# A change to a kernel

A Trainium2 kernel in raw Bass for eight cores. Each change is traced through the code before it is run; then its result is given, and at the end why.

## The inputs

From the reference program:

~~~python
kernel_name = 'mk_prb_d1_jaxref_1024_de68ec'
def setup_inputs(seed: int = 0):
    np.random.seed(seed)
    _w = jnp.asarray
    def _L0_attn_setup():
        import jax, jax.numpy as jnp
        import numpy as np
        DIM = 1024
        EPS = 1e-12
        def _rmsnorm(x, gamma):
            norm = jnp.sqrt(jnp.sum(x * x, axis=-1, keepdims=True))
            scale = jnp.asarray(np.sqrt(x.shape[-1]), x.dtype)
            return x / jnp.maximum(norm, EPS) * scale * gamma
        key = jax.random.key(seed)
        k1, k2, k3 = jax.random.split(key, 3)
        b, n, d = (2, 4096, DIM)
        x = jax.random.normal(k1, (b, n, d), dtype=jnp.float32)
        w_qkva = jax.random.normal(k2, (3 * d, d), dtype=jnp.float32) * (1.0 / np.sqrt(d))
        gamma = jnp.ones((d,), dtype=jnp.float32)
        return {'x': x, 'gamma': gamma, 'w_qkva': w_qkva}
    _L0_attn_in = _L0_attn_setup()
    def _L0_ffn_setup():
        import jax, jax.numpy as jnp
        import numpy as np
        LN_EPS = 1e-05
        def layernorm(x, g, b):
            mu = jnp.mean(x, axis=-1, keepdims=True)
            var = jnp.mean((x - mu) ** 2, axis=-1, keepdims=True)
            return (x - mu) * jax.lax.rsqrt(var + LN_EPS) * g + b
        def act_quant_fake(x):
            scale = 127.0 / jnp.clip(jnp.max(jnp.abs(x), axis=-1, keepdims=True), 1e-05)
            return jnp.clip(jnp.round(x * scale), -128.0, 127.0) / scale
        def weight_quant_fake(w):
            scale = 1.0 / jnp.clip(jnp.mean(jnp.abs(w)), 1e-05)
            return jnp.clip(jnp.round(w * scale), -1.0, 1.0) / scale
        def bitlinear(x, w, b):
            dqx = act_quant_fake(x)
            dqw = weight_quant_fake(w)
            return jnp.einsum('btd,hd->bth', dqx, dqw) + b
        key = jax.random.key(seed)
        ks = jax.random.split(key, 5)
        B, T, D, H = (8, 4096, 1024, 4096)
        return {'x': jax.random.normal(ks[0], (B, T, D), dtype=jnp.float32), 'ln1_g': jnp.ones((D,), jnp.float32), 'ln1_b': jnp.zeros((D,), jnp.float32), 'w1': jax.random.normal(ks[1], (H, D), dtype=jnp.float32) * (1.0 / np.sqrt(D)), 'b1': jax.random.normal(ks[2], (H,), dtype=jnp.float32) * 0.02, 'ln2_g': jnp.ones((H,), jnp.float32), 'ln2_b': jnp.zeros((H,), jnp.float32), 'w2': jax.random.normal(ks[3], (D, H), dtype=jnp.float32) * (1.0 / np.sqrt(H)), 'b2': jax.random.normal(ks[4], (D,), jnp.float32) * 0.02}
    _L0_ffn_in = _L0_ffn_setup()
    _d = {
        "L0_attn_x": _L0_attn_in["x"],
        "L0_attn_gamma": _L0_attn_in["gamma"],
        "L0_attn_w_qkva": _L0_attn_in["w_qkva"],
        "L0_ffn_ln1_g": _L0_ffn_in["ln1_g"],
        "L0_ffn_ln1_b": _L0_ffn_in["ln1_b"],
        "L0_ffn_w1": _L0_ffn_in["w1"],
        "L0_ffn_b1": _L0_ffn_in["b1"],
        "L0_ffn_ln2_g": _L0_ffn_in["ln2_g"],
        "L0_ffn_ln2_b": _L0_ffn_in["ln2_b"],
        "L0_ffn_w2": _L0_ffn_in["w2"],
        "L0_ffn_b2": _L0_ffn_in["b2"],
    }
    _x0 = _d["L0_attn_x"]
    _d["L0_attn_x"] = jax.random.normal(jax.random.fold_in(jax.random.key(seed), 1), (8, 4096, 1024), dtype=_x0.dtype)
    del _x0
    return _d
~~~

## The kernel

This version passes the check below. Parts that the changes do not touch are left out, as marked.

~~~python
import ml_dtypes
import numpy as np
from contextlib import ExitStack
import concourse.bass as bass
import concourse.mybir as mybir
from concourse.mybir import AluOpType as A, ActivationFunctionType as ACT
from concourse.bass_utils import run_bass_kernel_spmd
F32 = mybir.dt.float32
BF16 = mybir.dt.bfloat16
FP16 = mybir.dt.float16
FP8 = mybir.dt.float8e4
I32 = mybir.dt.int32
AX = mybir.AxisListType.X
N_CORES = 8
SEQ = 4096
D = 1024
H = 4096
NG = 8
NTL = 32
NSLOT = 64
MAGIC = 12582912.0
HALF = 1536.0
SEED = float(0x5F3759DF - 0x80000000)
GUARD = 1e-24 / 1024.0
NWQ = 24
NBUF = 16
def job(j):
# ... lines 28 to 46 left out
    m = q - 8
    return "round", 1, m, m if m < 8 else m % 4, 9 if m < 8 else 10 + (m - 8) // 4, 32 + q
def job_slot(j):
    if j < 32:
        return 7 + j * 13 // 32
    if j < 96:
        return 22 + (j - 32) * 24 // 64
    return 48 + (j - 96) * 15 // 32
SUM_SLOT = (20, 46)
NP = NTL // 2
KW = 12
ND = 3
LATE = 6
AHEAD = (3, 2, 2, 2, 2, 2)
STEPS = (1, 5, 6, 2, 7, 3, 4, 8)
STEPS_END = (1, 2, 5, 6, 7, 3, 4, 8)
def steps(P):
    return (2, 3, 4, 8) if P < ND else STEPS_END if P == NP - 1 else STEPS
def m2(P, step):
    return sum(len(steps(p)) for p in range(P)) + steps(P).index(step) + 1
def base(P):
    return 0 if P < 2 else (P - 1) % 2
def x_slot(n):
    return n if n < 4 else (n - 4) % 3
WQ_DVE = (0, 1, 3, 4, 6, 7, 9, 10, 12, 15, 16, 18, 21, 22)
WQ_ACT = (2, 5, 8, 11, 13, 14, 17, 19, 20, 23)
def build_program():
    nc = bass.Bass("TRN2", target_bir_lowering=False)
    x_h = nc.dram_tensor("x", [SEQ, D], F32, kind="ExternalInput").ap()
    wq_h = nc.dram_tensor("wq", [NWQ, 128, D], F32, kind="ExternalInput").ap()
    w1_h = nc.dram_tensor("w1", [32, 128, D], F32, kind="ExternalInput").ap()
    w2_h = nc.dram_tensor("w2", [32, 128, D], F32, kind="ExternalInput").ap()
    gam_h = nc.dram_tensor("gamma", [128, 8], F32, kind="ExternalInput").ap()
    b2_h = nc.dram_tensor("b2", [128, 8], F32, kind="ExternalInput").ap()
    g1_h = nc.dram_tensor("ln1g", [128, D], F32, kind="ExternalInput").ap()
    bl1_h = nc.dram_tensor("ln1b", [128, D], F32, kind="ExternalInput").ap()
    b1_h = nc.dram_tensor("b1", [4, D], F32, kind="ExternalInput").ap()
    g2_h = nc.dram_tensor("ln2g", [128, H], F32, kind="ExternalInput").ap()
    bl2_h = nc.dram_tensor("ln2b", [128, H], F32, kind="ExternalInput").ap()
    out_h = nc.dram_tensor("out", [SEQ, D], F32, kind="ExternalOutput").ap()
    at_h = nc.dram_tensor("at_scr", [D, SEQ], BF16, kind="Internal").ap()
    ident_h = nc.inline_tensor(np.eye(128, dtype=ml_dtypes.bfloat16), name="identc").ap()
    rows = lambda h, n: h[128 * n:128 * (n + 1), :]
    with ExitStack() as outer:
        SEM = lambda name: outer.enter_context(nc.semaphore(name))
        SB = lambda *aa: outer.enter_context(nc.sbuf_tensor(*aa))
# ... lines 93 to 133 left out
        s_qt = [SEM(f"s_qt{c}") for c in range(4)]
        s_m2 = SEM("s_m2")
        s_t1 = SEM("s_t1")
        s_t2 = SEM("s_t2")
        s_t3 = SEM("s_t3")
        s_t4 = SEM("s_t4")
        s_sum = SEM("s_sum")
        s_ab = SEM("s_ab")
        s_bc = SEM("s_bc")
        s_be = SEM("s_be")
        s_ea = SEM("s_ea")
        s_eb = SEM("s_eb")
        s_of11 = SEM("s_of11")
        s_of12 = SEM("s_of12")
        s_of21 = SEM("s_of21")
        s_of22 = SEM("s_of22")
        s_acc11 = SEM("s_acc11")
# ... lines 151 to 162 left out
        XB = SB("xb", [128, 3, D], F32)
        EAB = SB("eab", [128, D], F32)
        XS = [XB[:, 0, :], XB[:, 1, :], XB[:, 2, :], EAB[:, :]]
# ... lines 166 to 173 left out
        CST = SB("cst", [128, 3], F32)
        SW = SB("sw", [128, 4], F32)
        ST_MU = SB("st_mu", [128, 32], F32)
        ST_E = SB("st_e", [128, 32], F32)
# ... lines 178 to 180 left out
        TL = SB("tl", [128, 4], F32)
        GT = SB("gt", [128, 2, 2, 4], F32)
        TA = SB("ta", [128, 16], F32)
        ST_S2 = SB("st_s2", [128, 2], F32)
        ST_M2 = SB("st_m2", [128, 2], F32)
        VAR = SB("var", [128, 2], F32)
        RSD = SB("rsd", [128, 2], F32)
        EXPO = SB("expo", [128, 1], F32)
        ST_D2 = SB("st_d2", [128, 4], F32)
        def x_ready(e, n):
            if n < 4:
                e.wait_ge(s_xh[n], 16 * 9)
            else:
                e.wait_ge(s_xl[x_slot(n)], 16 * ((n - 4) // 3 + 1))
        def ln1_scales(v, n):
            x_ready(v, n)
            if n >= 1:
                v.wait_ge(s_r1, 2 * n)
            else:
                v.wait_ge(s_wsgn, 46)
            v.scalar_tensor_tensor(U1[:, :], XS[x_slot(n)], ST_MU[:, n:n + 1], G1[:, :],
                                   A.subtract, A.mult).then_inc(s_l1x, 1)
            v.drain()
            v.scalar_tensor_tensor(U1[:, :], U1[:, :], ST_E[:, n:n + 1], BL1[:, :], A.mult, A.add)
            v.drain()
            v.reduce_max(TL[:, 0:1], U1[:, :], axis=AX, apply_absolute_value=True)
            v.drain()
            v.tensor_scalar(ST_M1[:, n:n + 1], TL[:, 0:1], 1e-5, 1.0 / 127.0, A.max, A.mult)
            v.drain()
            v.reciprocal(ST_S1[:, n:n + 1], ST_M1[:, n:n + 1])
            v.drain().then_inc(s_vd, 1)
        def ln1_quant(v, n):
            r = n % 2
            v.wait_ge(s_r1, 2 * (n + 1))
            v.tensor_scalar(Q1H[:, r, :], Q1H[:, r, :], -HALF, None, A.add)
            v.drain().then_inc(s_q1, 1)
        def act_r1(sc, n):
            r = n % 2
            sc.wait_ge(s_vd, n + 1)
            if n >= 2:
                sc.wait_ge(s_xf[r], 16 * (n // 2))
            else:
                sc.wait_ge(s_tr, 31 + n)
            sc.activation(Q1H[:, r, :], U1[:, :], ACT.Identity, bias=CST[:, 2:3],
                          scale=ST_S1[:, n:n + 1]).then_inc(s_r1, 1)
            sc.activation(QX1[:, r, 1024:1152:32], ST_S1[:, n:n + 1].to_broadcast([128, 4]), ACT.Copy,
                          scale=SW[:, 0:1]).then_inc(s_r1, 1)
            sc.activation(ST_D1[:, n:n + 1], ST_M1[:, n:n + 1], ACT.Copy, scale=SW[:, 1:2]).then_inc(s_d1, 1)
        def sp_xf(sync, n):
            r = n % 2
            sync.wait_ge(s_q1, n + 1)
            if n >= 2:
                sync.wait_ge(s_m1, 4 * (n - 1))
            sync.dma_start_transpose(XF1[:, r, :, :], QX1[:, r, :]).then_inc(s_xf[r], 16)
        with ExitStack() as stA:
            S = lambda *aa: stA.enter_context(nc.sbuf_tensor(*aa))
            WST = S("wst", [128, 4, D], F32)
            WQT = S("wqt", [128, NWQ, 8, 128], BF16)
            XRF = S("xrf", [128, 2, 8, 512], BF16)
            AF = S("af", [128, 2, 512], F32)
            KS = S("ks", [128, 2, 512], F32)
            ATB = S("atb", [128, 2, 4, 512], BF16)
            U1B = S("u1b", [128, D], F32)
            IDENT = S("ident", [128, 128], BF16)
            ONES = S("ones", [128, 128], F32)
            GAM = S("gam", [128, 8], F32)
            B2C = S("b2c", [128, 8], F32)
            STATE = S("state", [128, 8], F32)
            BNS = S("bns", [128, 12], F32)
            MV = S("mv", [128, 4, 2], F32)
# ... lines 251 to 254 left out
            CA = S("ca", [128, 8], F32)
            CB = S("cb", [128, 8], F32)
            WS = S("ws", [128, 64], F32)
            WRED = S("wred", [128, 2], F32)
            SCR = S("scr", [128, 1], F32)
            PS = [stA.enter_context(nc.psum_tensor(f"pa{b}", [128, 512], F32)) for b in range(6)]
            PT = stA.enter_context(nc.psum_tensor("pt", [128, 2, D], BF16))
            PM = PS[2]
# ... lines 263 to 265 left out
                def wait_wq(K):
                    if K in WQ_DVE:
                        g.wait_ge(s_wqd, WQ_DVE.index(K) + 1)
                    else:
                        g.wait_ge(s_wqa, WQ_ACT.index(K) + 1)
                def load_w(h, c, b):
                    g.dma_start(buf[b], h[c, :, :]).then_inc(s_wl[b], 16)
# ... lines 273 to 284 left out
                def load_a(a):
                    if a < 8:
                        g.wait_ge(s_wsgn, a + 1)
                    else:
                        g.wait_ge(s_wabs, 32 + a - 8 + 1)
                    load_w(w2_h, a, a % 8)
# ... lines 291 to 312 left out
            def a_sync(sync):
                def load_x(m):
                    sync.dma_start(XS[m % 4], rows(x_h, m % NTL)).then_inc(s_xh[m % 4], 16)
                for m in range(4):
                    load_x(m)
# ... lines 318 to 320 left out
                def load_group(gr):
                    for m in range(4 * gr, 4 * gr + 4):
                        sync.wait_ge(s_xr, m - 3)
                        load_x(m)
                def at_store(f):
                    i, h = divmod(f, 2)
                    sync.wait_ge(s_atb, 4 * (f + 1))
                    sync.dma_start(
                        at_h[512 * h:512 * (h + 1), 512 * i:512 * (i + 1)].rearrange("(j p) t -> p j t", p=128),
                        ATB[:, f % 2, :, :]).then_inc(s_ats[f % 2], 16)
# ... lines 331 to 348 left out
                def stats_tile(m):
                    v.wait_ge(s_xh[m % 4], 16 * (m // 4 + 1))
                    v.bn_stats(BNS[:, 0:6], XS[m % 4][:, 0:512])
                    v.bn_stats(BNS[:, 6:12], XS[m % 4][:, 512:1024])
                    v.drain()
                    v.bn_aggr(MV[:, m % 4, :], BNS[:, :])
                    v.drain()
# ... lines 356 to 389 left out
                def norm(m):
                    gr, s = divmod(m, 4)
                    c = 4 * (gr % 2) + s
                    if m >= 2:
                        v.wait_ge(s_tr, m - 1)
                    v.tensor_scalar(QX1[:, m % 2, 0:1024], XS[m % 4], CA[:, c:c + 1], CB[:, c:c + 1],
                                    A.mult, A.add).then_inc(s_xr, 1)
                def wq_item(K):
                    b = K % 16
                    v.wait_ge(s_wl[b], 16 * (K // 16 + 1))
                    v.tensor_tensor(
                        WQT[:, K, :, :], buf[b].rearrange("p (c e) -> p c e", c=8),
                        GAM[:, :].unsqueeze(2).to_broadcast([128, 8, 128]), A.mult).then_inc(s_wqd, 1)
                def round_item(j):
                    kind, w, c, b, loads, o = job(j)
                    v.wait_ge(s_wl[b], 16 * loads)
                    v.tensor_scalar(buf[b], buf[b], SW[:, 2 * w:2 * w + 1], MAGIC, A.mult, A.add).then_inc(s_wrnd, 1)
                def mean_sum(w):
                    v.wait_ge(s_wabs, 32 * (w + 1))
                    v.reduce_sum(WRED[:, w:w + 1], WS[:, 32 * w:32 * (w + 1)], axis=AX).then_inc(s_wred, 1)
                def mean_scale(w):
                    v.wait_ge(s_mean, w + 1)
                    v.tensor_scalar(SW[:, 2 * w + 1:2 * w + 2], PM[:, w:w + 1], 1.0 / (4096.0 * 1024.0), 1e-5,
                                    A.mult, A.max).then_inc(s_msc, 1)
                    v.drain()
                    v.reciprocal(SW[:, 2 * w:2 * w + 1], SW[:, 2 * w + 1:2 * w + 2])
                    v.drain()
# ... lines 417 to 484 left out
            def a_scalar(sc):
                sc.wait_ge(s_const, 1)
                sc.activation(SCR[:, :], CST[:, 0:1], ACT.Sigmoid)
                sc.wait_ge(s_kload, 48)
                def xr_out(m):
                    gr, s = divmod(m, 4)
                    sc.wait_ge(s_tr, m + 1)
                    sc.activation(XRF[:, gr % 2, :, 128 * s:128 * (s + 1)],
                                  PT[:, m % 2, :].rearrange("p (c e) -> p c e", c=8), ACT.Identity).then_inc(s_xe, 1)
                def atb(s):
                    j = s % 8
                    f = s // 4
                    sc.wait_ge(s_mul, s + 1)
                    if f >= 2:
                        sc.wait_ge(s_ats[f % 2], 16 * (f // 2))
                    sc.activation(ATB[:, f % 2, s % 4, :], AF[:, s % 2, :], ACT.Identity,
                                  bias=B2C[:, j:j + 1]).then_inc(s_atb, 1)
                def wq_act(K):
                    b = K % 16
                    sc.wait_ge(s_wl[b], 16 * (K // 16 + 1))
                    for c in range(8):
                        a = sc.activation(WQT[:, K, c, :], buf[b][:, 128 * c:128 * (c + 1)], ACT.Copy,
                                          scale=GAM[:, c:c + 1])
                    a.then_inc(s_wqa, 1)
                def sum_item(j):
                    kind, w, c, b, loads, o = job(j)
                    sc.wait_ge(s_wl[b], 16 * loads)
                    if o >= 2:
                        sc.wait_ge(s_wabs, o - 1)
                    sc.activation(XF1[:, o % 2, 0:8, :], buf[b].rearrange("p (c e) -> p c e", c=8), ACT.Abs, accum_out=WS[:, o:o + 1]).then_inc(s_wabs, 1)
                def sign_item(j):
                    kind, w, c, b, loads, o = job(j)
                    sc.wait_ge(s_wrnd, o + 1)
                    if w == 0:
                        dst = W1T[:, c // 4, 1024 * (c % 4):1024 * (c % 4 + 1)]
                    else:
                        dst = W2T[:, (c + 8) % 32, :]
                    sc.activation(dst, buf[b], ACT.Sign, bias=CST[:, 1:2], saturate=False).then_inc(s_wsgn, 1)
# ... lines 523 to 526 left out
                for s in range(NSLOT):
                    i, j = divmod(s, 8)
                    m0 = 4 * (i + 1)
                    if s == 7:
                        xr_out(m0)
                    sc.wait_ge(s_mma, s + 1)
                    if s >= 2:
                        sc.wait_ge(s_atb, s - 1)
                    sc.activation(AF[:, s % 2, :], PS[3 * (s % 2)][:, :], ACT.Sigmoid).then_inc(s_sig, 1)
                    second_turn = s == 7 or (1 <= i < NG - 1 and j == 6)
                    if second_turn:
                        xr_out(m0 + 1)
                    if s >= 1:
                        atb(s - 1)
                    if 1 <= i < NG - 1 and j == 5:
                        xr_out(m0)
                    if second_turn:
                        xr_out(m0 + 2)
                        xr_out(m0 + 3)
                    if s <= 5:
                        for K in WQ_ACT[2:]:
                            if K // 3 == s + (3 if K % 3 == 1 else 2):
                                wq_act(K)
# ... lines 550 to 559 left out
            def a_tensor(t):
                t.wait_ge(s_const, 1)
                t.wait_ge(s_kload, 48)
                def xr_t(m):
                    t.wait_ge(s_xr, m + 1)
                    if m >= 2:
                        t.wait_ge(s_xe, m - 1)
                    for c in range(8):
                        tr = t.transpose(PT[:, m % 2, 128 * c:128 * (c + 1)], QX1[:, m % 2, 128 * c:128 * (c + 1)],
                                         IDENT[:, :])
                    tr.then_inc(s_tr, 1)
                for m in range(4):
                    xr_t(m)
                for s in range(NSLOT):
                    i, j = divmod(s, 8)
                    m0 = 4 * (i + 1)
                    turn = {}
                    if s == 6:
                        turn = {2: (m0,)}
                    if s == 7:
                        turn = {0: (m0 + 1,), 1: (m0 + 2, m0 + 3)}
                    if 1 <= i < NG - 1 and j == 5:
                        turn = {0: (m0,), 2: (m0 + 1,)}
                    if 1 <= i < NG - 1 and j == 6:
                        turn = {0: (m0 + 2,), 1: (m0 + 3,)}
                    for w in range(2):
                        if s == SUM_SLOT[w] + 2:
                            t.wait_ge(s_wred, w + 1)
                            t.wait_ge(s_mul, s - 1)
                            t.matmul(PM[:, w:w + 1], ONES[:, :], WRED[:, w:w + 1],
                                     start=True, stop=True).then_inc(s_mean, 1)
# ... lines 591 to 609 left out
        with ExitStack() as stB:
            S = lambda *aa: stB.enter_context(nc.sbuf_tensor(*aa))
# ... lines 612 to 617 left out
            SQJ = S("sqj", [128, D], BF16)
            SUM = S("sum", [128, 3, KW, 128], FP16)
            ATL = S("atl", [128, D], BF16)
            QX2O = S("qx2o", [128, H], FP16)
            OF = S("of", [128, 512], F32)
            PP = [stB.enter_context(nc.psum_tensor(f"pp{b}", [128, 1024], F32)) for b in range(4)]
            EA = EAB[:, 0:512]
            EB = EAB[:, 512:1024]
# ... lines 626 to 641 left out
            def banks(P):
                u = 2 * base(P + 1)
                return PP[u][:, 0:512], PP[u][:, 512:1024], PP[u + 1][:, 0:512], PP[u + 1][:, 512:1024]
            def b_gpsimd(g):
                def stored(n):
                    s = x_slot(n)
                    g.wait_ge(s_xo[s], 16 if n < 4 else 16 * ((n - 4) // 3 + 2))
                def add_store(n):
                    s = x_slot(n)
                    x_ready(g, n)
                    g.wait_ge(s_l1x, n + 1)
                    g.wait_ge(s_atl, 16 * (n + 1))
                    if n >= 2:
                        g.wait_ge(s_p2, n - 1)
                    g.tensor_tensor(XS[s], XS[s], ATL[:, :], A.add).then_inc(s_add, 1)
                    g.wait_ge(s_add, n + 1)
                    g.dma_start(rows(out_h, n), XS[s]).then_inc(s_xo[s], 16)
                def next_x(n):
                    s = x_slot(n)
                    stored(n - 3 if n >= 7 else n - 4)
                    g.dma_start(XS[s], rows(x_h, n)).then_inc(s_xl[s], 16)
                def rsd(n):
                    r = n % 2
                    g.wait_ge(s_var, n + 1)
                    g.tensor_tensor(RSD[:, r:r + 1], VAR[:, r:r + 1], EXPO[:, :], A.pow).then_inc(s_pow, 1)
                def accumulate(n, half, ready, src, done):
                    P = n // 2
                    g.wait_ge(ready, P + 1)
                    stored(n)
                    g.dma_start(rows(out_h, n)[:, 512 * half:512 * (half + 1)], src, accum_op=A.add).then_inc(done, 16)
                g.wait_ge(s_mmq, NSLOT)
                g.dma_start(BL2[:, :], bl2_h[:, :]).then_inc(s_bl2, 16)
# ... lines 674 to 680 left out
                next_x(6)
                add_store(3)
                for P in range(NP):
                    a, b = 2 * P + 2, 2 * P + 3
                    if P < NP - 1:
                        rsd(a)
                        if a + 2 < NTL:
                            add_store(a + 2)
                        if a + 5 < NTL:
                            next_x(a + 5)
                        accumulate(2 * P, 0, s_of11, OF[:, :], s_acc11)
                        rsd(b)
                        if b + 2 < NTL:
                            add_store(b + 2)
                        accumulate(2 * P, 1, s_of12, EA, s_acc12)
                        if b + 5 < NTL:
                            next_x(b + 5)
                    else:
                        accumulate(2 * P, 0, s_of11, OF[:, :], s_acc11)
                        accumulate(2 * P, 1, s_of12, EA, s_acc12)
                    accumulate(2 * P + 1, 0, s_of21, OF[:, :], s_acc21)
                    accumulate(2 * P + 1, 1, s_of22, EB, s_acc22)
                g.wait_ge(s_acc11, 16 * NP)
                g.wait_ge(s_acc12, 16 * NP)
                g.wait_ge(s_acc21, 16 * NP)
                g.wait_ge(s_acc22, 16 * NP)
            def b_sync(sync):
                def load_at(n):
                    if n >= 1:
                        sync.wait_ge(s_add, n)
                    sync.dma_start_transpose(ATL[:, :], at_h[:, 128 * n:128 * (n + 1)]).then_inc(s_atl, 16)
                def sp_qx2(n):
                    P, t = divmod(n, 2)
                    for c in range(4):
                        sync.wait_ge(s_q2, 4 * n + c + 1)
                        if P >= 1:
                            if t == 0:
                                sync.wait_ge(s_m2, m2(P - 1, 3))
                            elif P <= ND:
                                sync.wait_ge(s_m2, m2(P - 1, 8))
                            else:
                                sync.wait_ge(s_m2, m2(P - 1, 7 if 8 * c + 8 <= KW else 4 if 8 * c + 8 <= 2 * KW else 8))
                        sync.dma_start_transpose(
                            QX2F[:, t, 8 * c:8 * (c + 1), :],
                            QX2O[:, 1024 * c:1024 * (c + 1)]).then_inc(s_qt[c], 16)
                for r in range(2):
                    sync.wait_ge(s_ats[r], 16 * NG)
                load_at(0)
                sp_xf(sync, 2)
# ... lines 730 to 744 left out
            def b_vector(v):
                def head(n):
                    r = n % 2
                    v.wait_ge(s_sq, 4 * (n + 1))
                    v.tensor_reduce(TA[:, 0:2], GT[:, r, :, :], axis=AX, op=A.add)
                    v.drain()
                    v.tensor_scalar(TA[:, 2:4], TA[:, 0:2], 1.0 / 4096.0, None, A.mult)
                    v.drain()
                    v.scalar_tensor_tensor(TA[:, 4:5], TA[:, 2:3], TA[:, 2:3], TA[:, 3:4], A.mult, A.subtract,
                                           reverse1=True)
                    v.drain()
                    v.tensor_scalar(VAR[:, r:r + 1], TA[:, 4:5], 0.0, 1e-5, A.max, A.add).then_inc(s_var, 1)
                def center(n):
                    if n == 0:
                        v.wait_ge(s_g2l, 16)
                        for h in range(2):
                            v.wait_ge(s_ats[h], 16 * NG)
                    for c in range(4):
                        e = slice(1024 * c, 1024 * (c + 1))
                        if n >= 1:
                            v.wait_ge(s_r2, 4 * (n - 1) + c + 1)
                        v.scalar_tensor_tensor(U2[:, e], H1[:, (4 * n + c) % 7, :], TA[:, 2:3], G2[:, e],
                                               A.subtract, A.mult).then_inc(s_h1f, 1)
                def affine(n):
                    r = n % 2
                    v.drain()
                    v.tensor_scalar(TA[:, 5:6], VAR[:, r:r + 1], 0.5, None, A.mult)
                    v.drain()
                    v.wait_ge(s_pow, n + 1)
                    v.scalar_tensor_tensor(TA[:, 6:7], RSD[:, r:r + 1], TA[:, 5:6], RSD[:, r:r + 1], A.mult, A.mult)
                    v.drain()
                    v.scalar_tensor_tensor(TA[:, 9:10], TA[:, 6:7], 1.5, RSD[:, r:r + 1], A.subtract, A.mult,
                                           reverse0=True)
                    v.drain()
                    if n == 0:
                        v.wait_ge(s_bl2, 16)
                    v.scalar_tensor_tensor(U2[:, :], U2[:, :], TA[:, 9:10], BL2[:, :], A.mult, A.add).then_inc(s_p2, 1)
                    v.drain()
                def scales(n):
                    r = n % 2
                    v.reduce_max(TA[:, 11:12], U2[:, :], axis=AX, apply_absolute_value=True)
                    v.drain()
                    if n >= 2:
                        v.wait_ge(s_d2, n - 1)
                    v.tensor_scalar(ST_M2[:, r:r + 1], TA[:, 11:12], 1e-5, 1.0 / 127.0, A.max, A.mult)
                    v.drain()
                    v.reciprocal(ST_S2[:, r:r + 1], ST_M2[:, r:r + 1])
                    v.drain().then_inc(s_vsc, 1)
                def quant2(n):
                    for c in range(4):
                        v.wait_ge(s_r2, 4 * n + c + 1)
                        v.tensor_scalar(QX2O[:, 1024 * c:1024 * (c + 1)], QX2O[:, 1024 * c:1024 * (c + 1)],
                                        -HALF, None, A.add).then_inc(s_q2, 1)
                def weight_sums(out, x, y, done):
                    for k in range(0, KW, 3):
                        v.tensor_tensor(out[:, k:k + 3, :], x[:, k:k + 3, :], y[:, k:k + 3, :],
                                        A.subtract, saturate=False).then_inc(done, 1)
                def sums(P):
                    for c in range((2 * KW + 7) // 8):
                        v.wait_ge(s_qt[c], 16 * (2 * P + 2))
                    if P > ND:
                        v.wait_ge(s_m2, m2(P - 1, 3))
                    v.tensor_tensor(S1, A21, A22, A.add).then_inc(s_sum, 1)
                    v.drain()
                    v.tensor_tensor(S2, S1, A11, A.subtract).then_inc(s_sum, 1)
                    v.tensor_tensor(S3, A11, A21, A.subtract).then_inc(s_sum, 1)
                    v.drain()
                    v.tensor_tensor(S4, A12, S2, A.subtract).then_inc(s_sum, 1)
                def out12(P):
                    v.wait_ge(s_m2, m2(P, 3))
                    v.wait_ge(s_d2, 2 * P + 1)
                    n = (2 * P) % 4
                    c = banks(P)[2]
                    v.wait_ge(s_ea, P - ND + 1)
                    v.scalar_tensor_tensor(EA, c, ST_D2[:, n:n + 1], EA, A.mult, A.add).then_inc(s_of12, 1)
                def out22(P):
                    v.wait_ge(s_m2, m2(P, 8))
                    v.wait_ge(s_d2, 2 * P + 2)
                    n = (2 * P + 1) % 4
                    e = banks(P)[3]
                    v.wait_ge(s_eb, P - ND + 1)
                    v.scalar_tensor_tensor(EB, e, ST_D2[:, n:n + 1], EB, A.mult, A.add).then_inc(s_of22, 1)
                ln1_scales(v, 2)
# ... lines 828 to 839 left out
                ln1_scales(v, 4)
                quant2(1)
                ln1_scales(v, 5)
                ln1_quant(v, 4)
                for P in range(NP):
                    a, b = 2 * P + 2, 2 * P + 3
                    if ND <= P < LATE or P == NP - 1:
                        sums(P)
                    if P == NP - 1:
                        out12(P)
                        out22(P)
                        break
                    head(a)
                    center(a)
                    if P >= LATE:
                        sums(P)
                    if b + 2 < NTL:
                        ln1_quant(v, b + 2)
                    affine(a)
                    scales(a)
                    if P == ND - 1:
                        weight_sums(T4, B21, T2, s_t4)
                    head(b)
                    center(b)
                    quant2(a)
                    affine(b)
                    if P >= ND:
                        out12(P)
                    scales(b)
                    if P >= ND:
                        out22(P)
                    if P == 0:
                        weight_sums(T1, B12, B11, s_t1)
                    if P == 1:
                        weight_sums(T2, B22, T1, s_t2)
                    if P == ND - 1:
                        v.wait_ge(s_m2, m2(P, 8))
                        weight_sums(T3, B22, B12, s_t3)
                    if a + 4 < NTL:
                        ln1_scales(v, a + 4)
                    quant2(b)
                    if b + 4 < NTL:
                        ln1_scales(v, b + 4)
                        ln1_quant(v, a + 4)
            def b_scalar(sc):
                def gelu(n, c):
                    r = n % 2
                    g = 4 * n + c
                    P, i = divmod(g, 8)
                    u = 2 * ((base(P) + i // 2) % 2) + i % 2
                    sc.wait_ge(s_m1, g + 1)
                    if c == 0:
                        sc.wait_ge(s_d1, n + 1)
                    if g >= 7:
                        sc.wait_ge(s_h1f, g - 6)
                    sc.activation(H1[:, g % 7, :], PP[u][:, :], ACT.Gelu,
                                  scale=ST_D1[:, n:n + 1], accum_out=GT[:, r, 0, c:c + 1]).then_inc(s_gel, 1)
                def square(n, c):
                    r = n % 2
                    o = 4 * n + c
                    sc.wait_ge(s_gel, o + 1)
                    if o >= 1:
                        sc.wait_ge(s_sq, o)
                    sc.activation(SQJ[:, :], H1[:, o % 7, :], ACT.Square,
                                  accum_out=GT[:, r, 1, c:c + 1]).then_inc(s_sq, 1)
                def first(n, c):
                    gelu(n, c)
                    square(n, c)
                def round2(n, c):
                    r = n % 2
                    sc.wait_ge(s_vsc, n + 1)
                    if n >= 1:
                        sc.wait_ge(s_qt[c], 16 * n)
                    if c == 1:
                        if n >= 4:
                            sc.wait_ge(s_of12, n // 2 - 1)
                            sc.wait_ge(s_of22, n // 2 - 1)
                        sc.activation(ST_D2[:, n % 4:n % 4 + 1], ST_M2[:, r:r + 1], ACT.Copy,
                                      scale=SW[:, 3:4]).then_inc(s_d2, 1)
                    sc.activation(QX2O[:, 1024 * c:1024 * (c + 1)], U2[:, 1024 * c:1024 * (c + 1)], ACT.Identity,
                                  bias=CST[:, 2:3], scale=ST_S2[:, r:r + 1]).then_inc(s_r2, 1)
                def seed_b(P):
                    a, b, c, e = banks(P)
                    sc.wait_ge(s_m2, m2(P, 1))
                    sc.activation(b, a, ACT.Copy).then_inc(s_ab, 1)
                def keep_e(P):
                    a, b, c, e = banks(P)
                    n = 2 * P
                    sc.wait_ge(s_m2, m2(P, 5))
                    sc.wait_ge(s_d2, n + 2)
                    sc.wait_ge(s_acc12, 16 * P)
                    sc.wait_ge(s_acc22, 16 * P)
                    sc.activation(EA, e, ACT.Copy, scale=ST_D2[:, n % 4:n % 4 + 1]).then_inc(s_ea, 1)
                    sc.activation(EB, e, ACT.Copy, scale=ST_D2[:, n % 4 + 1:n % 4 + 2]).then_inc(s_eb, 1)
                def seed_c(P):
                    a, b, c, e = banks(P)
                    sc.wait_ge(s_m2, m2(P, 6))
                    sc.activation(c, b, ACT.Copy).then_inc(s_bc, 1)
                def seed_e(P):
                    a, b, c, e = banks(P)
                    sc.wait_ge(s_m2, m2(P, 7))
                    sc.activation(e, b, ACT.Copy).then_inc(s_be, 1)
                def out11(P):
                    a, b, c, e = banks(P)
                    n = 2 * P
                    sc.wait_ge(s_m2, m2(P, 2))
                    sc.wait_ge(s_d2, n + 1)
                    if P >= 1:
                        sc.wait_ge(s_acc21, 16 * P)
                    sc.activation(OF[:, :], a, ACT.Copy, scale=ST_D2[:, n % 4:n % 4 + 1]).then_inc(s_of11, 1)
                def direct12(P):
                    a, b, c, e = banks(P)
                    n = 2 * P
                    sc.wait_ge(s_m2, m2(P, 3))
                    if P == 0:
                        sc.wait_ge(s_xo[3], 16)
                    else:
                        sc.wait_ge(s_acc12, 16 * P)
                    sc.activation(EA, c, ACT.Copy, scale=ST_D2[:, n % 4:n % 4 + 1]).then_inc(s_of12, 1)
                def direct22(P):
                    a, b, c, e = banks(P)
                    n = 2 * P
                    sc.wait_ge(s_m2, m2(P, 8))
                    sc.wait_ge(s_d2, n + 2)
                    if P >= 1:
                        sc.wait_ge(s_acc22, 16 * P)
                    sc.activation(EB, e, ACT.Copy, scale=ST_D2[:, n % 4 + 1:n % 4 + 2]).then_inc(s_of22, 1)
                def out21(P):
                    a, b, c, e = banks(P)
                    n = 2 * P
                    sc.wait_ge(s_m2, m2(P, 4))
                    sc.wait_ge(s_acc11, 16 * (P + 1))
                    sc.activation(OF[:, :], b, ACT.Copy, scale=ST_D2[:, n % 4 + 1:n % 4 + 2]).then_inc(s_of21, 1)
                sc.wait_ge(s_mmq, NSLOT)
                sc.wait_ge(s_atb, NSLOT)
# ... lines 975 to 981 left out
                for c in range(4):
                    first(1, c)
                first(2, 0)
                for c in range(4):
                    round2(0, c)
                first(2, 1)
                first(2, 2)
                first(2, 3)
                first(3, 0)
                round2(1, 0)
                round2(1, 1)
                first(3, 1)
                round2(1, 2)
                round2(1, 3)
                act_r1(sc, 4)
                first(3, 2)
                act_r1(sc, 5)
                first(3, 3)
                for P in range(NP):
                    n = 2 * P
                    if P == NP - 1:
                        seed_b(P)
                        out11(P)
                        keep_e(P)
                        seed_c(P)
                        seed_e(P)
                        out21(P)
                        break
                    if P < ND:
                        for c in range(4):
                            round2(n + 2, c)
                        out11(P)
                        direct12(P)
                        out21(P)
                        direct22(P)
                    else:
                        seed_b(P)
                        keep_e(P)
                        seed_c(P)
                        for c in range(4):
                            round2(n + 2, c)
                        out11(P)
                        seed_e(P)
                        out21(P)
                    ahead = AHEAD[P] if P < len(AHEAD) else 0
                    if n + 4 < NTL:
                        for c in range(ahead):
                            first(n + 4, c)
                    for c in range(4):
                        round2(n + 3, c)
                    if n + 6 < NTL:
                        act_r1(sc, n + 6)
                    if n + 4 < NTL:
                        for c in range(ahead, 4):
                            first(n + 4, c)
                        if n + 7 < NTL:
                            act_r1(sc, n + 7)
                        for c in range(4):
                            first(n + 5, c)
            def b_tensor(t):
                def first(P):
                    for r in range(2):
                        t.wait_ge(s_xf[r], 16 * (P + 1))
                        for q in range(4):
                            i = 4 * r + q
                            u = 2 * ((base(P) + i // 2) % 2) + i % 2
                            if i == 0:
                                if P == 0:
                                    t.wait_ge(s_wsgn, 32)
                                    t.wait_ge(s_g1l, 16 * 6)
                                    t.wait_ge(s_sig, NSLOT)
                                    t.wait_ge(s_scan, NSLOT - 1)
                                    t.wait_ge(s_mul, NSLOT - 1)
                                else:
                                    t.wait_ge(s_gel, 6 if P == 1 else 8 * P)
                            if i == 2:
                                if P == 0:
                                    t.wait_ge(s_scan, NSLOT)
                                    t.wait_ge(s_mul, NSLOT)
                                    t.wait_ge(s_xe, NTL)
                                elif P == 1:
                                    t.wait_ge(s_gel, 8)
                                else:
                                    t.wait_ge(s_of11, P - 1)
                                    t.wait_ge(s_of12, P - 1)
                                    t.wait_ge(s_of21, P - 1)
                                    t.wait_ge(s_of22, P - 1)
                            if i == 4 or i == 6:
                                t.wait_ge(s_gel, 8 * P + i - 2)
                            if q % 2 == 0:
                                o = [PP[u + h // 2][:, 512 * (h % 2):512 * (h % 2 + 1)] for h in range(4)]
                                for h in range(4):
                                    w = 512 * (q // 2)
                                    t.matmul(o[h], XF1[32 * h:32 * h + 1, r, 8, :], B1R[32 * h:32 * h + 1, w:w + 512],
                                             start=True, stop=False)
                            for h in range(2):
                                for k in range(8):
                                    mm = t.matmul(o[2 * (q % 2) + h], XF1H[:, r, k, :],
                                                  W1T[:, k, 1024 * q + 512 * h:1024 * q + 512 * (h + 1)],
                                                  start=False, stop=(k == 7))
                            mm.then_inc(s_m1, 1)
                def product(out, x, w, fresh, last):
                    for k in range(KW):
                        mm = t.matmul(out, x[:, k, :], w[:, k, :], start=(fresh and k == 0),
                                      stop=(last and k == KW - 1), skip_group_check=not fresh)
                    return mm
                def direct(out, r, half):
                    for k in range(2 * KW, 32):
                        mm = t.matmul(out, QX2F[:, r, k, :], W2T[:, k, 512 * half:512 * (half + 1)],
                                      start=False, stop=(k == 31), skip_group_check=True)
                    return mm
                def second(P):
                    a, b, c, e = banks(P)
                    t.wait_ge(s_gel, min(8 * P + 14, 4 * NTL))
                    if P == 0:
                        t.wait_ge(s_wsgn, 64)
                    if P < ND:
                        for step, out, r, half in ((2, a, 0, 0), (3, c, 0, 1), (4, b, 1, 0), (8, e, 1, 1)):
                            for h in range(4):
                                t.wait_ge(s_qt[h], 16 * (2 * P + r + 1))
                                for k in range(8 * h, 8 * (h + 1)):
                                    mm = t.matmul(out, QX2F[:, r, k, :], W2T[:, k, 512 * half:512 * (half + 1)],
                                                  start=(k == 0), stop=(k == 31))
                            mm.then_inc(s_m2, 1)
                        return
                    p = P - ND
                    for step in steps(P):
                        if step == 1:
                            for h in range((KW + 7) // 8):
                                t.wait_ge(s_qt[h], 16 * (2 * P + 1))
                            mm = product(a, A11, B11, True, True)
                        if step == 5:
                            t.wait_ge(s_sum, 4 * p + 1)
                            if p == 0:
                                t.wait_ge(s_t1, KW // 3)
                            mm = product(e, S1, T1, True, True)
                        if step == 6:
                            t.wait_ge(s_sum, 4 * p + 2)
                            t.wait_ge(s_ab, p + 1)
                            if p == 0:
                                t.wait_ge(s_t2, KW // 3)
                            mm = product(b, S2, T2, False, True)
                        if step == 2:
# ... lines 1125 to 1129 left out
                        if step == 7:
                            t.wait_ge(s_sum, 4 * p + 3)
                            t.wait_ge(s_bc, p + 1)
                            if p == 0:
                                t.wait_ge(s_t3, KW // 3)
                            mm = product(b, S3, T3, False, True)
                        if step == 3:
# ... lines 1137 to 1140 left out
                        if step == 4:
                            t.wait_ge(s_be, p + 1)
                            t.wait_ge(s_qt[3], 16 * (2 * P + 2))
                            if p == 0:
                                t.wait_ge(s_t4, KW // 3)
                            product(b, A22, T4, False, False)
                            mm = direct(b, 1, 0)
                        if step == 8:
                            t.wait_ge(s_ea, p + 1)
                            t.wait_ge(s_eb, p + 1)
                            mm = direct(e, 1, 1)
                        mm.then_inc(s_m2, 1)
                first(0)
                first(1)
# ... lines 1155 to 1160 left out
        def _(g):
            a_gpsimd(g)
            b_gpsimd(g)
        @blk.sync
        def _(sync):
            a_sync(sync)
            b_sync(sync)
        @blk.vector
        def _(v):
            a_vector(v)
            b_vector(v)
        @blk.scalar
        def _(sc):
            a_scalar(sc)
            b_scalar(sc)
        @blk.tensor
        def _(t):
            a_tensor(t)
            b_tensor(t)
    return nc
_CACHE = {}
# ... lines 1182 to 1207 left out
~~~

## The check

Each version is built for the chip and then run in the instruction-level simulator with its race detector on. The run must end, and the outputs must be finite and agree with the reference within bounds. A version can fail by a data race, a semaphore race, a deadlock, NaN or inf, wrong values, a read of memory that it has not written, or a refusal by the build. The simulator fills memory that was never written with NaN and refuses most reads of bytes that still belong to an earlier tile.

## Change 1, to the kernel above

~~~diff
--- before.py
+++ after.py
@@ -56,12 +56,11 @@
 NP = NTL // 2
 KW = 12
 ND = 3
-LATE = 6
+LATE = 99
 AHEAD = (3, 2, 2, 2, 2, 2)
 STEPS = (1, 5, 6, 2, 7, 3, 4, 8)
-STEPS_END = (1, 2, 5, 6, 7, 3, 4, 8)
 def steps(P):
-    return (2, 3, 4, 8) if P < ND else STEPS_END if P == NP - 1 else STEPS
+    return STEPS if ND <= P < NP - 1 else (2, 3, 4, 8)
 def m2(P, step):
     return sum(len(steps(p)) for p in range(P)) + steps(P).index(step) + 1
 def base(P):
@@ -843,11 +842,9 @@
                 ln1_quant(v, 4)
                 for P in range(NP):
                     a, b = 2 * P + 2, 2 * P + 3
-                    if ND <= P < LATE or P == NP - 1:
+                    if ND <= P < LATE:
                         sums(P)
                     if P == NP - 1:
-                        out12(P)
-                        out22(P)
                         break
                     head(a)
                     center(a)
@@ -1000,12 +997,10 @@
                 for P in range(NP):
                     n = 2 * P
                     if P == NP - 1:
-                        seed_b(P)
                         out11(P)
-                        keep_e(P)
-                        seed_c(P)
-                        seed_e(P)
+                        direct12(P)
                         out21(P)
+                        direct22(P)
                         break
                     if P < ND:
                         for c in range(4):
@@ -1095,7 +1090,7 @@
                     t.wait_ge(s_gel, min(8 * P + 14, 4 * NTL))
                     if P == 0:
                         t.wait_ge(s_wsgn, 64)
-                    if P < ND:
+                    if P < ND or P == NP - 1:
                         for step, out, r, half in ((2, a, 0, 0), (3, c, 0, 1), (4, b, 1, 0), (8, e, 1, 1)):
                             for h in range(4):
                                 t.wait_ge(s_qt[h], 16 * (2 * P + r + 1))
~~~

### Trace

1. The diff, in order.
 - Constants: `LATE` goes 6 to 99 and `STEPS_END` goes. `steps(P)` gives `STEPS` for P = 3..14 and `(2, 3, 4, 8)` for P = 0..2 and 15. This moves the `s_m2` targets of pair 15.
 - `b_vector`: the guard before `sums(P)` becomes `ND <= P < LATE`; `out12`/`out22` of pair 15 go. This touches SUM, the A views of QX2F, `s_sum`, EA, EB, `s_of12`, `s_of22`.
 - `b_scalar`: pair 15 runs `out11`, `direct12`, `out21`, `direct22`. The seeds and `keep_e` go, and with them increments of `s_ab`, `s_bc`, `s_be`, `s_ea`, `s_eb`.
 - `b_tensor.second`: pair 15 takes the direct branch, reading QX2F with k = 0..31 for both rows.

2. `m2` counts. Pairs 0..2 give 4 steps each (12) and pairs 3..14 give 8 each (96), so pair 15 starts at 108: step 2 is 109, step 3 is 110, step 4 is 111, step 8 is 112. The direct branch increments once per entry in the order 2, 3, 4, 8, which agrees. Uses for pair 15 are `m2(P, 2)`, `3`, `4` and `8`, all present in the tuple; no `index` call asks for 1, 5, 6 or 7 there. `sp_qx2` and `sums` at P = 15 look at pair 14, which has all eight steps.

3. Semaphore totals. Does gpsimd still get `s_of12` and `s_of22` at 16? For pairs 0..2 the scalar engine gives one each, for 3..14 `out12`/`out22` do, and for 15 `direct12`/`direct22` do: 3 + 12 + 1 = 16. `s_ea`, `s_eb`, `s_ab`, `s_bc` and `s_be` are waited on only to p + 1 = 12 now, and 12 increments remain. The totals hold.

4. EA, EB and OF at pair 15. `direct12` waits `s_acc12` at 240, so the 15th DMA out of EA has landed; `direct22` waits `s_acc22` at 240. `out11` waits `s_acc21` at 240 and `out21` waits `s_acc11` at 256, so OF alternates safely. ST_D2 columns 2 and 3 are covered by `s_d2` at 31 in `out11` and 32 in `direct22`; `out21` uses column 3 with no wait on 32, a line it also lacked for pairs 0..2; `round2(31, 1)` on the same engine precedes it by a whole iteration, and what orders the two is `out21`'s own wait on `m2(15, 4)`, since step 4 waits `s_qt` at 16·32, which stands behind `s_q2` and `s_r2` of tile 31. Nothing new follows here.

5. PSUM of pair 15. `base(16)` is 1, so u = 2 and the banks are in PP[2] and PP[3]. The last Gelu reads there end by `t.wait_ge(s_gel, min(8 * P + 14, 4 * NTL))` = 128. Outputs of pair 13, which used the same banks, are covered in `first(15)` by the waits for 14 on the four `s_of` semaphores. Four groups sit in four separate 2 KiB banks, each opening with `start=(k == 0)`. Each copy waits for its own step. PSUM is ordered.

6. Does `sums` before `head` for P = 6..14 deadlock? Take P = 6. It waits for `s_qt[0..2]` at 16·14, the transposes of tile 13, and `m2(5, 3)`. Tile 13 was quantised by `quant2(b)` in iteration 5; the scalar engine issues `round2(13, c)` in iteration 5 without a Gelu ahead of it that needs `center(14)`: `first(14, 0..1)` needs `s_h1f` up to 51, and `center(12)` alone brings it to 52. Tile 13's transposes wait for steps 7, 4 and 8 of pair 5, which need `seed_e(5)`, `keep_e(5)` and `s_sum` from iteration 5, all earlier in program order. For P = 7 AHEAD is 0, so even less stands before `round2`. The tail of `b_tensor` that orders `first` and `second` is left out; nothing printed makes a cycle.

7. Pair 15 on the vector engine. With LATE = 99 the test `ND <= P < LATE` is 3 <= 15 < 99, so `sums(15)` still runs, then `break`. Its results are no longer read, as the direct branch has no S operand. Is it harmless? It depends on where S1..S4 lie. Their definitions are in left-out lines, but printed lines bound them: `SUM` is `[128, 3, KW, 128]`, three blocks for four sums.

8. Which sum shares memory with something else? In `sums` no wait follows the first, so each destination must be free then.
 - S1, S2 and S3 or S4 in one SUM block would overwrite an operand of steps 5, 6 or 7 that TensorE may still be reading.
 - A11 is read by step 1 with no order against the sums, and A22 is still needed raw by step 4, so neither can be a destination. A12 feeds S4 itself; the step that reads it is in left-out lines, though a pair product on A12 is the only product of the scheme not printed.
 - A21 is in no printed product, and its last use in `sums` is S3 = A11 − A21.
 
 So A21 is the natural fourth block. S4 or S3? `sp_qx2` refills tile t = 1, chunk 0 (k 0..7, inside A21) after step 7 of the pair before, where step 7 reads S3. Step 3 comes after step 7 in `STEPS`, so a sum kept there for step 3 would be overwritten. The lines fit S3 written in place over A21, that is QX2F[:, 1, 0:12, :].

9. Follow that at pair 15. `sums(15)` waits `s_qt[0..2]` at 16·32 and `m2(14, 3)`, then writes S3 over row 1, k = 0..11. `second(15)` reads `QX2F[:, 1, k, :]` for k = 0..31 at steps 4 and 8, waiting only on `s_qt[h]` at 16·32. There is no `s_sum` wait in that branch, and `sums` has no wait on `m2(15, 4)` or `m2(15, 8)`. Both engines start from the same transposes and nothing orders the DVE write with the TensorE reads. The architecture page of the Trainium skill says engines are independent and that unsynchronised access to the same memory is a hazard.
 The old branch never read raw A21 there: step 7 took S3 behind `s_sum`, and the raw direct reads began at k = 24.

10. Timing. Steps 2 and 3 are 64 matmuls of 512 columns, ample time for three vector sums, so step 4 would probably multiply A11 − A21 in place of A21 and tile 31 would be wrong as well. The missing order itself exists on every schedule.

11. Weighing. Counts, banks, EA/EB/OF and the loop order hold. The fault is the leftover `sums(15)` writing S3 over operands that the direct branch now reads raw. The location of S3 is inferred from SUM's three blocks and the step-7 wait. The forecast is a data race on QX2F row 1, with wrong values behind it.

Verdict before the run: it fails with a data race (chance of passing: 13 in 100).

### Result

The version failed with a data race.

~~~text
RaceCondition: Single-core race (core 0)
WRITE(qx2f) without proper synchronization with prior op READ(qx2f) which is PE instruction #5939, but this WRITE is only synchronized with PE instructions through #5874.
Prior Instruction I-13918 :  PE Matmult out=[dt.float32@pp2_set+512:[[1024, 128], [1, 512]]] in=[dt.float8e4@w2f_set:[[32768, 128], [1, 512]], dt.float16@qx2f_set+4096:[[8192, 128], [1, 128]]] start_tensor_calc=True stop_tensor_calc=False tile_size=(128, 128) tile_position=(0, 0) 
Current Instruction I-4693 : DVE TensorTensor out=[dt.float16@qx2f_set+4096:[[8192, 128], [1, 1536]]] in=[dt.float16@qx2f_set:[[8192, 128], [1, 1536]], dt.float16@qx2f_set+4096:[[8192, 128], [1, 1536]]] op=AluOpType.subtract  update:S[s_sum]++1
~~~

## Trying a fix

Step 9 found this fault: the DVE write of 1536 elements at `qx2f_set+4096` is S3 of `sums(15)`. PE #5939 is the first matmul of step 4 in pair 15, and the DVE is ordered only through #5874. `LATE = 99` lets that call run; it has to stop at pair 14. The same slip likely exists on the weight side, which the trace missed: `weight_sums(T3, B22, B12, s_t3)` waits for `m2(P, 8)` of the last early direct pair, so T3 likely lies over B12 in W2T. Pair 15 would then read B22 − B12 at steps 3 and 8. After step 7 of pair 14, B22 − T3 gives B12 back, and TensorE must wait for it.

~~~diff
--- before.py
+++ after.py
@@ -57,5 +57,5 @@
 KW = 12
 ND = 3
-LATE = 99
+LATE = NP - 1
 AHEAD = (3, 2, 2, 2, 2, 2)
 STEPS = (1, 5, 6, 2, 7, 3, 4, 8)
@@ -846,4 +846,6 @@
                         sums(P)
                     if P == NP - 1:
+                        v.wait_ge(s_m2, m2(P - 1, 7))
+                        weight_sums(T3, B22, T3, s_t3)
                         break
                     head(a)
@@ -1092,4 +1094,6 @@
                         t.wait_ge(s_wsgn, 64)
                     if P < ND or P == NP - 1:
+                        if P == NP - 1:
+                            t.wait_ge(s_t3, 2 * (KW // 3))
                         for step, out, r, half in ((2, a, 0, 0), (3, c, 0, 1), (4, b, 1, 0), (8, e, 1, 1)):
                             for h in range(4):
~~~

With `LATE = NP - 1` the sums run for pairs 3 to 14 only, so nothing writes S3 over row 1 in pair 15. The restore starts after the last T3 product, is exact on small integers, and brings `s_t3` from 4 to 8, which TensorE awaits before pair 15. It needs only pair 14 of TensorE, so no cycle arises. If T3 lay elsewhere, the restore would be harmless. The left-out view definitions are the remaining risk. Chance of passing: 88 in 100.

The patched version passed the check.

The run confirms that the race is gone and the outputs are right; the patched version was not run on a chip. It cures the fault: `sums(15)` no longer runs. T3's place over B12 is a guess at left-out lines, and no run tested the restore alone. TensorE's `s_t3` wait stands before step 2, which reads half 0 only; before step 3 would do, so that overlap is given up.

## Why change 1 failed

The deciding rule comes from the code and the message: nothing orders the DVE's write of S3 with TensorE's raw reads of that block in pair 15. Before the change, `direct` began at k = 24, no printed product read raw A21, and step 7 took S3 behind `s_sum`. A chip would likely give wrong values for tile 31 too (not run): engines are independent per the Trainium skill's architecture page, and step 8 reads row 1 again after step 4.

The trace in hindsight. The forecast was right, by the right cause. Steps 7 to 9 decided it; S3's place was inferred in step 8 from printed lines, its definition being left out, and the message settles it.

Step 10 is false in "ample time for three vector sums": steps 2 and 3 need row 0 only (`s_qt` at 16·31), while `sums(15)` waits for 16·32, so those 64 matmuls can finish first; the message has the read before the write.

Step 4 is false in "by a whole iteration": `round2(31, 1)` stands near the end of iteration 14, and only its own rounding, `round2(31, 2)`, `round2(31, 3)`, `out11` and `direct12` stand before `out21`.

The trace missed the likely loss of B12, hinted at by the wait on `m2(P, 8)` before T3. The patched version writes B12's values back to T3's place wherever that is, so its pass does not show whether B12 was lost. Step 8 is false in "the only product of the scheme not printed": the lines of steps 2 and 3 are both left out, and no printed product reads S4 either.

To carry over. When a loop trip is switched from a derived-operand path to a direct one, check that the preparation for the old path no longer overwrites, without order, a raw operand that the trip now reads, and that every raw operand, activations and weights alike, that an earlier sum overwrote in place is restored before it is read.
